# A change to a kernel

A Trainium2 kernel in raw Bass. Each change is traced through the code before it is run; then its result is given, and at the end why.

## The inputs

From the reference program:

~~~python
kernel_name = 'mk_decoder_preln_d1_seqx_r8_5bf762'
~~~

The reference program's inputs, by name, type and shape:

~~~text
x: float32 [32, 128, 128]
ctx_1024: float32 [32, 128, 128]
fside_Bx16xSxS2_0: float32 [32, 16, 128, 128]
fside_SxS2_0: float32 [128, 128]
mask_BxS2_bf0: bool [32, 128]
L0_attn_Wq: float32 [128, 128]
L0_attn_Wk: float32 [128, 128]
L0_attn_Wv: float32 [128, 128]
L0_attn_Wf: float32 [128, 256]
L0_attn_g_norm_w: float32 [32]
L0_attn_Wo: float32 [128, 128]
L0_xattn_Wq: float32 [128, 128]
L0_xattn_bq: float32 [128]
L0_xattn_Wk: float32 [128, 128]
L0_xattn_bk: float32 [128]
L0_xattn_Wv: float32 [128, 128]
L0_xattn_bv: float32 [128]
L0_xattn_Wo: float32 [128, 128]
L0_xattn_bo: float32 [128]
L0_ffn_wi: float32 [512, 128]
L0_ffn_bi: float32 [512]
L0_ffn_wo: float32 [128, 512]
L0_ffn_bo: float32 [128]
L0_ffn_lora_A: float32 [8, 16, 128]
L0_ffn_lora_B: float32 [8, 512, 16]
L0_ffn_gate_w: float32 [8, 128]
L0_ffn_gate_b: float32 [8]
~~~

## The kernel

This version passes the check below. Parts that the changes do not touch are left out, as marked.

~~~python
import concourse.bass as bass
from concourse import mybir
from contextlib import ExitStack
B, T, D = 32, 128, 128
GH, GK, GM = 4, 32, 64
XH, XD = 16, 8
XG = 4
NI = XH // XG
F, E, R = 512, 8, 16
FC = F // 128
PAIRS = B // 2
GROUP = 4
# ... lines 13 to 16 left out
def need(engine, semaphore, count):
    if isinstance(count, int) and count <= 0:
        return
    engine.wait_ge(semaphore, count)
# ... lines 21 to 27 left out
def decoder(nc, x, ctx_in, fside, amask, kmask, g_wq, g_wk, g_wv, g_wf, g_norm, g_wo,
# ... lines 29 to 33 left out
    with stack:
        def sb(name, shape, dt=fp32):
            return stack.enter_context(nc.sbuf_tensor(name, shape, dt))
# ... lines 37 to 39 left out
        ident = sb("ident", [128, 128])
        ones = sb("ones", [128, 128])
# ... lines 42 to 47 left out
        g_wqkf = sb("g_wqkf", [128, 512])
        g_wv_sb = sb("g_wv_sb", [128, 128])
        g_wo_raw = sb("g_wo_raw", [128, 128])
        g_wo_sb = sb("g_wo_sb", [128, 128])
        g_norm_col = sb("g_norm_col", [128, 1])
        mask_a = sb("mask_a", [128, 128])
        mask_b = sb("mask_b", [128, 128])
        tri_centred = sb("tri_centred", [128, 128])
        head_mask = sb("head_mask", [128, 2])
        same_head = sb("same_head", [128, 128])
        neg_mean = sb("neg_mean", [128, GROUP])
        lower = sb("lower", [128, GROUP])
        minus_one = sb("minus_one", [128, 2])
        slot_eps = sb("slot_eps", [128, 1])
        x_wT = sb("x_wT", [128, 4, 128])
        bq_raw = sb("bq_raw", [128, 1])
        bq_col = sb("bq_col", [128, 1])
        bk_col = sb("bk_col", [128, 1])
        bv_col = sb("bv_col", [128, 1])
        bv_wide = sb("bv_wide", [128, 128])
        bo_row = sb("bo_row", [1, 128])
        x_bias = sb("x_bias", [128, 128])
        in_head = sb("in_head", [128, XH])
        k_mask = sb("k_mask", [128, XG])
        half_mask = sb("half_mask", [128, 128])
        amask_sb = sb("amask_sb", [128, 128])
        kmask_sb = sb("kmask_sb", [128, B * 128], u8)
        la_raw = sb("la_raw", [128, 128])
        gw_raw = sb("gw_raw", [E, 128])
        woT = sb("woT", [128, FC, 128])
        laT = sb("laT", [128, 128])
        gwT = sb("gwT", [128, E])
        bi_col = sb("bi_col", [128, FC])
        neg_bi = sb("neg_bi", [128, FC])
        fbo_row = sb("fbo_row", [1, 128])
        twos = sb("twos", [1, 128])
        f_bias = sb("f_bias", [128, 128])
        gb_sb = sb("gb_sb", [128, E])
        before = sb("before", [128, E, E])
        P = sb("c_P", [128, 2, XH, 128])
        spare = P[:].rearrange("p q (n c) t -> p (q n) c t", c=FC)
        x_w_raw, wi_raw, lb_raw, wo_raw, bi_wide, lb_in = (spare[:, k, :, :] for k in range(6))
        HIGH, LOW = 0, 1
        PASSES = ((HIGH, HIGH), (HIGH, LOW), (LOW, HIGH))
        NT = GROUP * 128
        xs = sb("xs", [128, 2, 2, NT], fp32r)
# ... lines 94 to 100 stand in the diff
            n = 1
            for k in shape[1:]:
                n *= k
            part = shared[:, at[0]:at[0] + n]
            at[0] += n
            assert at[0] <= SHARED
            names = "abcde"[:len(shape) - 1]
            if len(names) == 1:
                return part
            return part.rearrange(f"p ({' '.join(names)}) -> p {' '.join(names)}", **dict(zip(names, shape[1:])))
        banks = stack.enter_context(nc.psum_tensor("banks", [128, 8, 512], fp32))
        s_x = [sem(f"x_loaded{i}") for i in range(6)]
        s_gw = sem("slot_weights_loaded")
        s_go = sem("slot_output_weights_loaded")
        s_xw = sem("cross_weights_loaded")
        s_fw = sem("expert_weights_loaded")
        s_lb = sem("lora_b_ordered")
        s_small = sem("small_weights_loaded")
        s_km = sem("key_mask_loaded")
        s_ident = sem("identity_made")
        s_masks = sem("slot_masks_made")
        s_const = sem("constants_made")
        s_passed = sem("waits_passed")
        s_cstep = sem("constant_step")
        s_wT = sem("weights_transposed")
        s_wcopy = sem("transposed_weights_copied")
        s_dconst = sem("vector_constants_made")
        x_d = x.rearrange("b t d -> t b d")
        out_d = out.rearrange("b t d -> t b d")
        X_PARTS = ((0, 2), (2, 4), (4, 8), (8, 16), (16, 24), (24, 32))
        def bank(i):
            return banks[:, i, :]
        def x_part(sp, i):
            lo, hi = X_PARTS[i]
            sp.dma_start(X[:, lo:hi, :], x_d[:, lo:hi, :]).then_inc(s_x[i], 16)
        def setup_sync(sp):
            x_part(sp, 0)
            for src, lo in ((g_wq, 0), (g_wk, 128), (g_wf, 256)):
                sp.dma_start(g_wqkf[:, lo:lo + src.shape[1]], src).then_inc(s_gw, 16)
            sp.dma_start(g_wv_sb[:], g_wv).then_inc(s_gw, 16)
            x_part(sp, 1)
            sp.dma_start(wi_raw, wi.rearrange("(c p) d -> p c d", p=128)).then_inc(s_fw, 16)
            sp.dma_start(lb_in.rearrange("p c k -> p (c k)").rearrange("p (e n) -> p e n", e=E),
                         lora_b.rearrange("e (p c) r -> p e (c r)", c=FC)).then_inc(s_fw, 16)
            sp.dma_start(wo_raw, wo.rearrange("d (c f) -> d c f", c=FC)).then_inc(s_fw, 16)
            sp.dma_start(la_raw[:], lora_a.rearrange("e r d -> (e r) d")).then_inc(s_fw, 16)
# ... lines 147 to 156 left out
                x_part(sp, i)
            sp.dma_start(kmask_sb[:], kmask.rearrange("b s -> (b s)")[None, :].broadcast_to([128, B * 128])).then_inc(s_km, 16)
        def setup_loads(act):
            for i, w in enumerate((x_wq, x_wk, x_wv, x_wo)):
                act.dma_start(x_w_raw[:, i, :], w).then_inc(s_xw, 16)
            for dst, src in ((bq_raw, x_bq), (bk_col, x_bk), (bv_col, x_bv)):
                act.dma_start(dst[:], src[:, None]).then_inc(s_xw, 16)
            act.dma_start(bo_row[:], x_bo[None, :]).then_inc(s_xw, 16)
            act.dma_start(amask_sb[:], amask).then_inc(s_xw, 16)
        GW, GO, XW, FW, SMALL = 16 * 4, 16 * 5, 16 * 9, 16 * 5, 16 * (FC + 2)
        pool_steps = [0]
        def pool_step(pool, ins):
            pool_steps[0] += 1
            ins.then_inc(s_cstep, 1)
            pool.wait_ge(s_cstep, pool_steps[0])
        def fill(pool, *tiles):
            for tile, value in tiles:
                pool_step(pool, nc.gpsimd.memset(tile[:], value))
        def keep(pool, m, op, base, pattern, per_partition, other=0.0):
            pool_step(pool, nc.gpsimd.affine_select(out=m[:], in_=m[:], compare_op=op, fill=other, base=base,
                                                    pattern=pattern, channel_multiplier=per_partition))
        def in_block(pool, m, heads, width):
            keep(pool, m, ALU.is_ge, 0, [[-width, heads]], 1)
            keep(pool, m, ALU.is_ge, width - 1, [[width, heads]], -1)
        def setup_identity(pool):
            fill(pool, (minus_half, -0.5), (minus_one, -1.0), (slot_eps, GK * EPS), (eps_tile, EPS), (ident, 0.0))
            keep(pool, ident, ALU.not_equal, 0, [[-1, 128]], 1, other=1.0)
            pool.sem_inc(s_ident, 1)
        def setup_slot_masks(pool):
            fill(pool, (tri_centred, 1.0 / GATE_DIV), (head_mask, 1.0), (same_head, 1.0), (mask_a, -float(GK) ** -0.5), (mask_b, -1.0))
            for m in (tri_centred, mask_a, mask_b):
                keep(pool, m, ALU.is_ge, 0, [[1, 128]], -1)
            pool_step(pool, nc.gpsimd.tensor_scalar(tri_centred[0:T // 2, :], tri_centred[0:T // 2, :], -1.0 / GATE_DIV, None,
                                                    ALU.add))
            for h in range(GH):
                columns = same_head[:, GK * h:GK * h + GK]
                keep(pool, columns, ALU.is_ge, -GK * h, [[0, GK]], 1)
                keep(pool, columns, ALU.is_ge, GK * h + GK - 1, [[0, GK]], -1)
            for g in range(2):
                rows = head_mask[64 * g:64 * g + 64, :]
                keep(pool, rows, ALU.is_ge, 0, [[-GK, 2]], 1)
                keep(pool, rows, ALU.is_ge, GK - 1, [[GK, 2]], -1)
            pool.sem_inc(s_masks, 1)
        def setup_lora(pool):
            pool.wait_ge(s_fw, FW)
# ... lines 202 to 209 stand in the diff
            for place, weight, unit in pieces:
                last = nc.tensor.transpose(place, weight, unit)
            last.then_inc(s_wT, 1)
        def setup_tensor_0(pe):
            pe.wait_ge(s_xw, XW)
            turn_weights((bank(6)[:, 128 * i:128 * i + 128], x_w_raw[:, i, :], ident[:]) for i in range(4))
        def setup_tensor_1(pe):
            pe.wait_ge(s_fw, FW)
            turn_weights((bank(7)[:, 128 * c:128 * c + 128], wi_raw[:, c, :], ident[:]) for c in range(FC))
            turn_weights(((bank(3)[:, 0:128], la_raw[:], ident[:]), (bank(3)[:, 128:128 + E], gw_raw[:], ident[0:E, 0:E])))
            turn_weights((bank(5)[:, 128 * c:128 * c + 128], wo_raw[:, c, :], ident[:]) for c in range(FC))
            pe.wait_ge(s_lb, 1)
            places = bank(4).rearrange("k (p c) -> k c p", c=FC)
            turn_weights((places[:, c, :], lb_raw[:, c, :], ident[:]) for c in range(FC))
        def setup_tensor_2(pe):
            pe.wait_ge(s_const, 1)
            pe.wait_ge(s_wcopy, 4)
            pe.wait_ge(s_dconst, 2)
            pe.wait_ge(s_small, SMALL)
            nc.tensor.matmul(bank(6)[:, 0:128], bv_wide[:], x_wT[:, 3, :], start=True, stop=False)
            nc.tensor.matmul(bank(6)[:, 0:128], ones[0:1, :], bo_row[:], start=False, stop=True)
            for c in range(FC):
                nc.tensor.matmul(bank(6)[:, 128:256], bi_wide[:, c, :], woT[:, c, :], start=(c == 0), stop=False)
            nc.tensor.matmul(bank(6)[:, 128:256], twos[:], fbo_row[:], start=False, stop=True).then_inc(s_wT, 1)
        def setup_vector_0(dve):
            dve.wait_ge(s_xw, XW)
            nc.vector.tensor_scalar(half_mask[:], amask_sb[:], 0.5, None, ALU.mult)
            nc.vector.tensor_scalar(bq_col[:], bq_raw[:], 0.5 * float(XD) ** -0.5, None, ALU.mult)
            nc.vector.tensor_copy(bv_wide[:], bv_col[:].broadcast_to([128, 128])).then_inc(s_dconst, 1)
            dve.wait_ge(s_small, SMALL)
            nc.vector.tensor_scalar(neg_bi[:], bi_col[:], -1.0, None, ALU.mult)
            nc.vector.tensor_copy(bi_wide, bi_col[:, :, None].broadcast_to([128, FC, 128])).then_inc(s_dconst, 1)
            dve.wait_ge(s_wT, 1)
            nc.vector.tensor_copy(x_wT[:].rearrange("p i d -> p (i d)"), bank(6)).then_inc(s_wcopy, 1)
            dve.wait_ge(s_wT, 2)
            nc.vector.tensor_copy(wi_s[:, HIGH, :], bank(7)).then_inc(s_wcopy, 1)
            dve.wait_ge(s_wT, 3)
            nc.vector.tensor_copy(laT[:], bank(3)[:, 0:128])
            nc.vector.tensor_copy(gwT[:], bank(3)[:, 128:128 + E]).then_inc(s_wcopy, 1)
        def setup_vector_1(dve):
            dve.wait_ge(s_wT, 4)
            nc.vector.tensor_copy(woT[:].rearrange("p i d -> p (i d)"), bank(5)).then_inc(s_wcopy, 1)
            dve.wait_ge(s_wT, 5)
            nc.vector.tensor_copy(lb_s[:, HIGH, :], bank(4)).then_inc(s_wcopy, 1)
            dve.wait_ge(s_wcopy, 2)
# ... lines 255 to 259 left out
            nc.vector.tensor_reduce(k_mask[:], in_head[:].rearrange("p (i j) -> p j i", j=XG), AX.X, ALU.add)
            nc.vector.tensor_scalar(g_wo_sb[:], g_wo_raw[:], g_norm_col[:], float(GK) ** 0.5, ALU.mult,
                                    ALU.mult).then_inc(s_dconst, 1)
# ... lines 263 to 292 left out
        G = {n: sem("g_" + n) for n in (
            "stats", "aggr", "vareps", "rstd", "lower", "neg", "xn", "xTp", "xT", "z", "abs", "exp1", "ln", "ls", "sig", "dec",
            "silu", "qbd", "csum", "eminus", "s", "sTp", "sT", "a", "am", "l", "vp", "v",
# ... lines 296 to 299 left out
        def inner(ap, n):
            return ap[:, :, None].broadcast_to([128, ap.shape[1], n])
        def gsa_tensor(pe, t, par, gate, turn, intra, mix, finish, ahead):
            def x_turned():
# ... lines 304 to 306 left out
                for b in range(2):
                    last = nc.tensor.transpose(bank(2)[:, 128 * b:128 * b + 128], xn[:, b, :], ident[:])
                last.then_inc(G["xTp"], 1)
            def queries_keys_gates():
                need(pe, G["xT"], t + 1)
                need(pe, G["silu"], t)
                both = xT[:, par, :, :].rearrange("p b t -> p (b t)")
                for w in range(2):
                    nc.tensor.matmul(bank(0)[:, 256 * w:256 * w + 256], g_wqkf[:, 128 * w:128 * w + 128], both, start=True, stop=True)
                for b in range(2):
                    last = nc.tensor.matmul(bank(1)[:, 256 * b:256 * b + 256], xT[:, par, b, :], g_wqkf[:, 256:512],
# ... lines 318 to 325 left out
            def values():
                p, q = t - 1, 1 - par
                need(pe, G["s"], p + 1)
                for b in range(2):
                    last = nc.tensor.matmul(bank(3)[:, 128 * b:128 * b + 128], xT[:, q, b, :], g_wv_sb[:], start=True, stop=True)
                last.then_inc(G["vp"], 1)
            def s_turned():
                p, q = t - 1, 1 - par
# ... lines 334 to 336 left out
                for b in range(2):
                    for c in range(2):
                        i = 2 * b + c
                        last = nc.tensor.transpose(bank(2)[:, 128 * i:128 * i + 128], sp_[:, q, b, 128 * c:128 * c + 128], ident[:])
                last.then_inc(G["sTp"], 1)
            def attention():
                p, q = t - 2, par
# ... lines 344 to 351 left out
            def slot_logits():
                p, q = t - 2, par
# ... lines 354 to 359 left out
            def weights_turned():
# ... lines 361 to 363 left out
                for b in range(2):
                    for c in range(2):
                        i = 2 * b + c
                        last = nc.tensor.transpose(bank(7)[:, 128 * i:128 * i + 128], pp[:, b, 128 * c:128 * c + 128], ident[:])
                last.then_inc(G["ppTp"], 1)
            def slot_mix():
                p, q = t - 3, 1 - par
# ... lines 371 to 380 left out
            def outputs():
                p, q = t - 3, 1 - par
# ... lines 383 to 403 left out
            if finish:
# ... lines 405 to 415 left out
            if turn:
                values()
# ... lines 418 to 421 left out
            if finish:
                project_out()
        def gsa_normalise(act, p):
            need(act, G["neg"], p + 1)
            need(act, G["xTp"], p)
            for b in range(2):
                last = nc.scalar.activation(xn[:, b, :], X[:, 2 * p + b, :] if isinstance(p, int) else
                                            X[:, bass.ds(2 * p + b, 1), :].rearrange("p a d -> p (a d)"),
                                            ACT.Identity, bias=neg_mean[:, b:b + 1], scale=rstd[:, b:b + 1])
            last.then_inc(G["xn"], 1)
        def gsa_scalar(act, t, par, gate, turn, intra, mix, finish, ahead):
            def x_turned():
                need(act, G["xTp"], t + 1)
                need(act, G["vp"], t - 1)
                nc.scalar.copy(xT[:, par, :, :], bank(2)[:, 0:256].rearrange("p (b t) -> p b t", b=2)).then_inc(G["xT"], 1)
# ... lines 437 to 440 left out
            def exps():
                need(act, G["abs"], t + 1)
                nc.scalar.activation(wk[:], wk[:], ACT.Exp, scale=-1.0).then_inc(G["exp1"], 1)
            def logs():
                need(act, G["exp1"], t + 1)
                nc.scalar.activation(wk[:], wk[:], ACT.Ln, bias=1.0).then_inc(G["ln"], 1)
            def sigmoids():
# ... lines 448 to 450 left out
                nc.scalar.activation(sg[:], LS[:, 0, :], ACT.Exp).then_inc(G["sig"], 1)
            def decays():
# ... lines 453 to 455 left out
                nc.scalar.activation(dec[:].rearrange("p b m -> p (b m)"), LS[:, 1, :], ACT.Exp, scale=1.0 / GATE_DIV).then_inc(G["dec"], 1)
            def decay_exps():
                p, q = t - 1, 1 - par
# ... lines 459 to 462 left out
                nc.scalar.activation(Ep[:, q, :, :], csum, ACT.Exp)
                nc.scalar.activation(csum, csum, ACT.Exp, scale=-1.0).then_inc(G["eminus"], 1)
            def s_turned():
                p, q = t - 1, 1 - par
                need(act, G["sTp"], p + 1)
                need(act, G["b"], p - 1)
                nc.scalar.copy(spT[:, q, :, :, :].rearrange("p b c t -> p (b c t)"), bank(2)).then_inc(G["sT"], 1)
            def slot_exps():
                need(act, G["shift"], t - 1)
                nc.scalar.activation(lg[:], lg[:], ACT.Exp).then_inc(G["p"], 1)
            def weights_turned():
                p, q = t - 3, 1 - par
                need(act, G["ppTp"], p + 1)
                need(act, G["b"], p - 1)
                nc.scalar.copy(ppT[:, q, :, :, :].rearrange("p b c t -> p (b c t)"), bank(7)).then_inc(G["ppT"], 1)
            def outputs():
                p, q = t - 3, 1 - par
                need(act, G["o"], p + 1)
                need(act, G["onT"], p - 1)
                nc.scalar.copy(un[:, q, :], bank(6)[:, 0:256]).then_inc(G["un"], 1)
            def root_logs():
# ... lines 484 to 486 left out
                nc.scalar.activation(rt[:], bank(2)[:, 0:256], ACT.Ln, bias=slot_eps[:, 0:1]).then_inc(G["rt"], 1)
            def roots():
# ... lines 489 to 491 left out
                nc.scalar.activation(rr[:], rt[:], ACT.Exp, scale=-0.5).then_inc(G["r"], 1)
# ... lines 493 to 496 left out
            if finish:
# ... lines 498 to 500 left out
            if finish:
# ... lines 502 to 526 left out
        def gsa_vector(dve, t, par, gate, turn, intra, mix, finish, ahead):
            def log_sigmoid():
                p = t
                need(dve, G["ln"], p + 1)
# ... lines 531 to 535 left out
            def silu():
                p, q = t - 1, 1 - par
                need(dve, G["sig"], p + 1)
                need(dve, G["a"], p - 1)
                nc.vector.tensor_tensor(qkT[:, q, :, :, :].rearrange("p w b t -> p (w b t)"), bank(0), sg[:],
                                        ALU.mult).then_inc(G["silu"], 1)
            def slots():
                p, q = t - 1, 1 - par
# ... lines 544 to 546 left out
                nc.vector.scalar_tensor_tensor(sp_[:, q, :, :].rearrange("p b m -> p (b m)"),
                                               dec[:].rearrange("p b m -> p (b m)"), 1.0, bank(3),
                                               ALU.subtract, ALU.mult).then_inc(G["s"], 1)
            def causal_attention():
# ... lines 551 to 553 left out
                nc.vector.tensor_tensor(Am[:], banks[:, 4:6, :].rearrange("p a (h t) -> p (a h) t", t=128),
                                        bc(mask_a[:], 2 * GH), ALU.mult).then_inc(G["am"], 1)
            def slot_logits():
                p, q = t - 2, par
                need(dve, G["l"], p + 1)
                lgp = bank(4).rearrange("p (h m) -> p h m", m=GM)
                nc.vector.tensor_tensor(lgp, lgp, Ep[:, q, :, :].rearrange("p b (h m) -> p (b h) m", m=GM), ALU.mult).then_inc(G["lgts"], 1)
            def slot_maxima():
# ... lines 562 to 567 left out
                nc.vector.tensor_tensor(lg[:], lgp, inner(mx[:], GM), ALU.subtract).then_inc(G["shift"], 1)
# ... lines 569 to 573 left out
            def slot_sums_inverted():
# ... lines 575 to 577 left out
                nc.vector.reciprocal(ri[:], rs[:]).then_inc(G["ri"], 1)
            def causal_mix():
# ... lines 580 to 582 left out
                nc.vector.tensor_tensor(Bm[:], banks[:, 6:8, :].rearrange("p a (h t) -> p (a h) t", t=128),
                                        bc(mask_b[:], 2 * GH), ALU.mult).then_inc(G["bm"], 1)
            def values():
                p, q = t - 1, 1 - par
                need(dve, G["vp"], p + 1)
                need(dve, G["o"], p - 1)
                nc.vector.tensor_copy(vS[:, q, :, :], bank(3)[:, 0:256].rearrange("p (b v) -> p b v", b=2)).then_inc(G["v"], 1)
# ... lines 590 to 611 left out
            if turn:
                values()
            if intra:
                slot_sums_inverted()
            if finish:
# ... lines 617 to 619 left out
        def gsa_rstd(pool, p):
# ... lines 621 to 623 left out
            nc.gpsimd.tensor_tensor(lower[:, 0:2], meanvar[:, 0:2, 0], minus_one[:, 0:2], ALU.mult).then_inc(G["lower"], 1)
# ... lines 625 to 630 left out
            nc.gpsimd.tensor_tensor(neg_mean[:, 0:2], lower[:, 0:2], rstd[:, 0:2], ALU.mult).then_inc(G["neg"], 1)
        def gsa_pool(pool, t, par, gate, turn, intra, mix, finish, ahead):
            def heads_apart():
                p, q = t - 1, 1 - par
# ... lines 635 to 638 left out
                nc.gpsimd.tensor_tensor(qbd[:, q, :, :, :], queries, heads, ALU.mult).then_inc(G["qbd"], 1)
            def squares():
                p, q = t - 3, 1 - par
                need(pool, G["un"], p + 1)
                need(pool, G["ss"], p)
                nc.gpsimd.tensor_tensor(sq[:], un[:, q, :], un[:, q, :], ALU.mult).then_inc(G["sq"], 1)
            def outputs_normalised():
                p, q = t - 4, par
                need(pool, G["r"], p + 1)
                need(pool, G["y"], p)
                nc.gpsimd.tensor_tensor(onT[:].rearrange("p b t -> p (b t)"), un[:, q, :], rr[:], ALU.mult).then_inc(G["onT"], 1)
            def slot_products():
                p, q = t - 2, par
                need(pool, G["p"], p + 1)
                need(pool, G["ppTp"], p)
                nc.gpsimd.tensor_tensor(pp[:].rearrange("p b m -> p (b m)"), lg[:].rearrange("p h m -> p (h m)"),
                                        Ep[:, q, :, :].rearrange("p b m -> p (b m)"), ALU.mult).then_inc(G["pe"], 1)
            def slot_weights():
                p = t - 2
                need(pool, G["pe"], p + 1)
                need(pool, G["ri"], p + 1)
                slots = pp[:].rearrange("p b (h m) -> p (b h) m", m=GM)
                nc.gpsimd.tensor_tensor(slots, slots, inner(ri[:], GM), ALU.mult).then_inc(G["pp"], 1)
            def roots_ahead():
                gsa_rstd(pool, t + 1)
            if ahead:
                roots_ahead()
            if finish:
                outputs_normalised()
            if intra:
                slot_products()
            if turn:
                heads_apart()
            if intra:
                slot_weights()
            if mix:
                squares()
        def gsa_peeled(tick, t):
            tick(t, t % 2, *(0 <= t - k < PAIRS for k in (0, 1, 2, 3, 4, -1)))
        def gsa_loop(engine, tick):
            with engine.Fori(6, PAIRS - 2, 2) as t:
                tick(t, 0, True, True, True, True, True, True)
                tick(t + 1, 1, True, True, True, True, True, True)
        ctxb = sb("c_ctx", [128, 2, 128])
        fs = sb("c_fside", [128, 2, XH, 128])
# ... lines 684 to 707 stand in the diff
        def x_tensor(pe, m, q, norm, project, scores, attend, finish):
            n = 2 * m + q
            o = 1 - q
            def all_scores():
                need(pe, C["q"], n + 2)
                need(pe, C["kbd"], n + 2)
                need(pe, C["tt"], 4 * n + 4)
                for i in range(NI):
                    rows = slice(32 * i, 32 * i + 32)
                    nc.tensor.matmul(bank(SCORE_BANKS[i]), qx[rows, o, :], kbd[rows, o, :, :].rearrange("p j s -> p (j s)"),
                                     start=True, stop=True).then_inc(C["sc"], 1)
            def inputs_turned():
                need(pe, C["xn"], n + 3)
                need(pe, s_ctx[q], 16 * (m + 2))
                need(pe, C["x2"], n - 1)
# ... lines 723 to 736 stand in the diff
                else:
                    need(pe, C["x2"], n - 1)
                    need(pe, C["v"], min(n + 1, B))
                if finish:
# ... lines 741 to 747 stand in the diff
                if i == 1:
                    need(pe, C["ptA"], n)
                else:
                    need(pe, C["ptD"], 3 * n + max(0, i - 1))
                for j in range(XG):
                    last = nc.tensor.transpose(bank(2 + i % 2)[:, 128 * j:128 * j + 128], P[:, q, XG * i + j, :], ident[:])
                last.then_inc(C["pt"], 1)
# ... lines 755 to 774 stand in the diff
            if project:
                queries_keys()
            if finish:
                mix_values()
            if attend:
                weights_turned(2)
            if scores or finish:
                outputs_values()
            if attend:
                weights_turned(3)
        def x_scalar(act, m, q, norm, project, scores, attend, finish):
            n = 2 * m + q
            o = 1 - q
# ... lines 788 to 801 stand in the diff
                nc.scalar.activation(qx[:, q, :], bank(0)[:, 0:128], ACT.Identity, bias=bq_col[:],
# ... lines 803 to 812 stand in the diff
                nc.scalar.copy(PTs[:, q, 3, :], bank(3)).then_inc(C["ptA"], 1)
            if attend:
# ... lines 815 to 830 stand in the diff
            n = 2 * m + q + k
            return X[:, n, :] if isinstance(n, int) else X[:, bass.ds(n, 1), :].rearrange("p a d -> p (a d)")
        def x_vector(dve, m, q, norm, project, scores, attend, finish):
            n = 2 * m + q
            o = 1 - q
            def score(i):
                need(dve, C["fm"], n + 2)
                need(dve, C["pt"], 4 * n - 3 + i)
                hold(dve, C["sc"], 4 * n + i + 5, s_passed)
                for j in range(XG):
                    h = XG * i + j
                    last = nc.vector.tensor_tensor_reduce(out=P[:, o, h, :], in0=bank(SCORE_BANKS[i])[:, 128 * j:128 * j + 128],
                                                          in1=fm[:, o, h, :], scale=-2.0, scalar=3.0e38, op0=ALU.add,
                                                          op1=ALU.min, accum_out=mn[:, o, h:h + 1])
                last.then_inc(C["tt"], 1)
            def statistics():
                need(dve, C["xn"], n + 3)
                need(dve, C["aggr"], n + 3)
                nc.vector.bn_stats(stats[:, 0, :], x_row(m, q, 3)).then_inc(C["stats"], 1)
            def aggregates():
                need(dve, C["vareps"], n + 3)
                hold(dve, C["stats"], n + 4, s_passed)
                nc.vector.bn_aggr(meanvar[:, 0, :], stats[:, 0, :]).then_inc(C["aggr"], 1)
            def normalise():
                need(dve, C["rstd"], n + 4)
                need(dve, C["Tp"], n + 3)
                nc.vector.tensor_scalar(xn2[:], x_row(m, q, 3), meanvar[:, 0, 0:1], rstd[:, 0:1],
                                        ALU.subtract, ALU.mult).then_inc(C["xn"], 1)
            def masks():
                need(dve, C["fm"], n + 2)
                km = kmask_sb[:, bass.ds((n + 2) * T, T)]
# ... lines 862 to 889 stand in the diff
                statistics()
                aggregates()
            if scores:
                score(0)
            if attend:
                weights_turned(0)
            if scores:
                score(1)
            if attend:
                weights_turned(1)
            if scores:
                score(2)
            if finish:
                outputs()
            if scores:
# ... lines 905 to 917 stand in the diff
            n = 2 * m + q
            def output_bias():
                need(pool, C["xn"], n + 3)
                nc.gpsimd.tensor_tensor(x_row(m, q, 2), x_row(m, q, 2), x_bias[:], ALU.add).then_inc(C["xbias"], 1)
            def roots():
                need(pool, C["aggr"], n + 4)
                need(pool, C["rstd"], n + 3)
                nc.gpsimd.tensor_tensor(vareps[:, 0:1], meanvar[:, 0, 1:2], eps_tile[:, 0:1], ALU.add).then_inc(C["vareps"], 1)
                need(pool, C["vareps"], n + 4)
                need(pool, C["xn"], n + 3)
                nc.gpsimd.tensor_tensor(rstd[:, 0:1], vareps[:, 0:1], minus_half[:, 0:1], ALU.pow).then_inc(C["rstd"], 1)
            def biases():
                need(pool, C["cm"], n + 3)
                need(pool, s_fs[q], 32 * (m + 2))
                need(pool, C["tt"], 4 * n + 4)
                nc.gpsimd.tensor_tensor(fm[:, q, :, :], fs[:, q, :, :], bc(cm[:], XH), ALU.add).then_inc(C["fm"], 1)
            def keys_apart():
                need(pool, C["k"], n + 3)
                need(pool, C["sc"], 4 * n + 4)
                nc.gpsimd.tensor_tensor(kbd[:, q, :, :], bc(kx[:], XG), inner(k_mask[:], 128), ALU.mult).then_inc(C["kbd"], 1)
            if project:
                output_bias()
                biases()
                keys_apart()
            if norm:
                roots()
        def x_peeled(step, n):
            step(n // 2, n % 2, *(0 <= n + k < B for k in (3, 2, 1, 0, -1)))
        def x_loop(engine, step):
            with engine.Fori(1, B // 2 - 2, 1) as m:
                step(m, 0, True, True, True, True, True)
                step(m, 1, True, True, True, True, True)
        def x_loads(sp):
            def load(m, q):
                n = 2 * m + q
                need(sp, C["Tp"], n - 1)
                sp.dma_start(ctxb[:, q, :], ctx_in[bass.ds(n, 1)].rearrange("o s d -> (o s) d")).then_inc(s_ctx[q], 16)
                need(sp, C["fm"], n - 1)
                bias = fside[bass.ds(n, 1)].rearrange("o h t s -> (o t) h s")
                for half in range(2):
                    rows = slice(64 * half, 64 * half + 64)
                    sp.dma_start(fs[rows, q, :, :], bias[rows, :, :]).then_inc(s_fs[q], 16)
            load(0, 0)
            load(0, 1)
            with sp.Fori(1, B // 2, 1) as m:
# ... lines 963 to 970 left out
        ex = carve([128, GROUP, E])
# ... lines 972 to 986 left out
        M = {n: sem("f_" + n) for n in (
            "stats", "aggr", "vareps", "rstd", "xn", "Tp", "xT", "lg", "up", "uT", "l0", "mx", "sh", "ex", "fl", "gt", "eq",
            "eq2", "sum", "rank", "top", "et", "num", "den", "rden", "vs", "hot1", "hot", "hp", "um", "i1", "r1", "i2", "h",
            "y", "out", "bias", "added",
            "x_high", "x_low", "u_high", "u_low")}
        s_out = [sem(f"stored{i}") for i in range(2)]
        def f_tensor(pe, m, q, norm, route, expert):
            t = 2 * m + q
            def x_turned():
                need(pe, M["xn"], t + 1)
                need(pe, M["uT"], t)
                for b in range(GROUP):
                    last = nc.tensor.transpose(bank(1)[:, 128 * b:128 * b + 128], xn3[:, b, :], ident[:])
# ... lines 1000 to 1010 left out
            def choices_turned():
                need(pe, M["hot"], t + 1)
                need(pe, M["um"], t)
                for w in range(2):
                    for b in range(GROUP):
                        last = nc.tensor.transpose(bank(5 + w)[:, 128 * b:128 * b + 128], hot[:, w, b, :], ident[:])
# ... lines 1017 to 1062 left out
        def f_scalar(act, m, q, norm, route, expert):
            t = 2 * m + q
            p = t - 1
            def relu(c):
                need(act, M["i1"], FC * p + c + 1)
                need(act, M["h"], FC * (p - 1) + c + 1)
                nc.scalar.activation(r1[:, c, :], bank(2 + c % 2), ACT.Relu, bias=bi_col[:, c:c + 1]).then_inc(M["r1"], 1)
            def x_turned():
                need(act, M["Tp"], t + 1)
                need(act, M["x_low"], t - 1)
                nc.scalar.copy(xT3[:, q, :], bank(1)).then_inc(M["xT"], 1)
            def x_high():
                need(act, M["xT"], t + 1)
                need(act, M["i1"], FC * (t - 1))
                nc.scalar.copy(xs[:, q, HIGH, :], xT3[:, q, :]).then_inc(M["x_high"], 1)
            def lora_inner():
                need(act, M["up"], t + 1)
                need(act, M["u_low"], t)
                nc.scalar.copy(uT[:], bank(1)).then_inc(M["uT"], 1)
                need(act, M["uT"], t + 1)
                need(act, M["um"], t)
                nc.scalar.copy(us[:, HIGH, :], uT[:]).then_inc(M["u_high"], 1)
            def gate_exps():
                need(act, M["sh"], t + 1)
                need(act, M["den"], t)
                nc.scalar.activation(ex[:], lgt[:], ACT.Exp).then_inc(M["ex"], 1)
# ... lines 1089 to 1102 left out
        def f_vector(dve, m, q, norm, route, expert):
# ... lines 1104 to 1120 left out
            def normalise():
# ... lines 1122 to 1124 left out
                for b in range(GROUP):
                    last = nc.vector.tensor_scalar(xn3[:, b, :], src[:, b, :], meanvar[:, b, 0:1], rstd[:, b:b + 1],
                                                   ALU.subtract, ALU.mult)
                last.then_inc(M["xn"], 1)
            def logits():
# ... lines 1130 to 1133 left out
                step(nc.vector.tensor_tensor(lgt[:], lgt[:], inner(rmx[:], E), ALU.subtract), "sh")
            def ranks():
                need(dve, M["ex"], t + 1)
# ... lines 1137 to 1141 left out
                flat = before[:].rearrange("p e j -> p (e j)")[:, None, :].broadcast_to([128, GROUP, E * E])
                tf = ties[:].rearrange("p b e j -> p b (e j)")
                step(nc.vector.tensor_tensor(tf, tf, flat, ALU.mult), "eq2")
# ... lines 1145 to 1147 left out
            def choices():
                need(dve, M["rank"], t + 1)
                need(dve, M["hp"], t)
                wide = inner(rank[:], R)
# ... lines 1152 to 1155 left out
            def gates():
                step(nc.vector.tensor_scalar(top[:], rank[:], 2.0, None, ALU.is_lt), "top")
                step(nc.vector.tensor_tensor(top[:], top[:], ex[:].rearrange("p b e -> p (b e)"), ALU.mult), "et")
                nc.vector.tensor_reduce(num[:], top[:].rearrange("p (b e) -> p b e", e=E), AX.X, ALU.add).then_inc(M["num"], 1)
                step(nc.vector.tensor_reduce(den[:], ex[:], AX.X, ALU.add), "den")
                step(nc.vector.reciprocal(rden[:], den[:]), "rden")
                need(dve, M["num"], t + 1)
                need(dve, M["out"], t - 1)
                need(dve, M["bias"], t - 1)
                nc.vector.tensor_tensor(vs[:, q, :], num[:], rden[:], ALU.mult).then_inc(M["vs"], 1)
            def chosen_inner():
# ... lines 1167 to 1169 left out
                for w in range(2):
                    for part in (HIGH, LOW):
                        last = nc.vector.tensor_tensor(um[:, q, w, part, :], bank(5 + w), us[:, part, :], ALU.mult)
# ... lines 1173 to 1178 left out
            def add_to_stream():
# ... lines 1180 to 1183 left out
                for b in range(GROUP):
                    last = nc.vector.scalar_tensor_tensor(y3[:, o, b, :], bank(7)[:, 128 * b:128 * b + 128], vs[:, o, b:b + 1],
                                                          old[:, b, :], ALU.mult, ALU.add)
# ... lines 1187 to 1209 left out
        def f_pool(pool, m, q, norm, route, expert):
# ... lines 1211 to 1224 left out
            def output_bias():
                need(pool, M["vs"], t + 1)
                need(pool, M["added"], t)
                nc.gpsimd.tensor_tensor(gated_bias[:], bc(f_bias[:], GROUP), inner(vs[:, q, :], 128), ALU.mult).then_inc(M["bias"], 1)
                need(pool, M["bias"], t + 1)
# ... lines 1230 to 1342 left out
        def _(dve):
# ... lines 1344 to 1384 left out
            dve.wait_ge(C["x2"], 2 * GROUP)
# ... lines 1386 to 1390 left out
            dve.wait_ge(C["x2"], B)
# ... lines 1392 to 1396 left out
        def _(pe):
# ... lines 1398 to 1436 left out
            pe.wait_ge(C["tt"], 4 * B)
            f_peeled(experts, 0)
            x_peeled(cross, B)
            pe.wait_ge(C["x2"], B)
# ... lines 1441 to 1448 left out
def kernel(**inputs):
# ... lines 1450 to 1459 left out
    out = nc.dram_tensor("out_dram", (B, T, D), _mybir.dt.float32, kind="ExternalOutput").ap()
# ... lines 1461 to 1463 left out
~~~

## The check

Each version is built for the chip and then run in the instruction-level simulator with its race detector on. The run must end, and the outputs must be finite and agree with the reference within bounds. A version can fail by a data race, a semaphore race, a deadlock, NaN or inf, wrong values, a read of memory that it has not written, or a refusal by the build. The simulator fills memory that was never written with NaN and refuses most reads of bytes that still belong to an earlier tile. The race detector takes semaphore waits and drains, with what follows from them, as order. Queue order serves between TensorE's matmuls and transposes, except in the row-tile case below; on another engine it does not order a compute instruction's write after an earlier compute instruction's read, whatever the distance. It also counts as data races, when nothing orders them, two engines on one PSUM bank and 32-partition quadrant, reads included; two matmuls from different row tiles of one tiling mode into one bank and quadrant; and two Pool instructions in which different Q7 cores both read or both write the same 16 partitions, the cores being counted from each operand's start partition. A wait on an engine's compute instruction covers its earlier compute instructions. Most reads of SBUF or PSUM bytes last written under another tensor's name are refused, padding included.

## Change 1, to the kernel above

~~~diff
--- before.py
+++ after.py
@@ -94,7 +94,7 @@
         um = sb("um", [128, 2, 2, 2, NT], fp32r)
         wi_s = sb("wi_s", [128, 2, F], fp32r)
         lb_s = sb("lb_s", [128, 2, F], fp32r)
-        SHARED = 20736
+        SHARED = 18432
         shared = sb("shared", [128, SHARED])
         at = [0]
         def carve(shape):
@@ -202,8 +202,9 @@
             nc.gpsimd.tensor_copy(lb_raw.rearrange("p c (e r) -> p c e r", r=R),
                                   lb_in.rearrange("p c k -> p (c k)").rearrange("p (e c r) -> p c e r", e=E, c=FC)).then_inc(s_lb, 1)
         def setup_constants(pool):
-            fill(pool, (ones, 1.0), (twos, 2.0), (vp, 0.0), (in_head, 1.0), (before, 1.0))
+            fill(pool, (ones, 1.0), (twos, 2.0), (vp, 0.0), (head_ones, 0.0), (in_head, 1.0), (before, 1.0))
             keep(pool, before, ALU.is_gt, 0, [[1, E], [-1, E]], 0)
+            pool_step(pool, nc.gpsimd.memset(head_ones[:].rearrange("p (j w) -> p j w", j=XG)[:, :, 0:XD], 1.0))
             in_block(pool, in_head, XH, XD)
             pool.sem_inc(s_const, 1)
         def turn_weights(pieces):
@@ -684,24 +685,22 @@
         fm = sb("c_bias", [128, 2, XH, 128])
         cm = sb("c_cm", [128, 128])
         xn2 = sb("c_xn", [128, 128])
-        cT = sb("c_cT", [128, 2, 128])
+        xcT = sb("c_xcT", [128, 2, 2, 128])
         qx = sb("c_q", [128, 2, 128])
         kx = sb("c_k", [128, 128])
         VPAD = XG * (32 + XD)
         vp = sb("c_vpad", [128, 2, NI * VPAD])
         mn = sb("c_min", [128, 2, XH])
-        rsx = sb("c_sum", [128, 2, XH])
+        head_ones = sb("c_ones", [128, VPAD])
         at[0] = late
         kbd = carve([128, 2, XG, 128])
         PTs = carve([128, 2, NI, 512])
-        xT2 = carve([128, 128])
-        rx = carve([128, XH, XD])
-        RT = carve([128, 128])
+        log_den = carve([128, 128])
+        inv_den = carve([128, 128])
         oTs = carve([128, 128])
-        rc = carve([128, XH])
         C = {n: sem("c_" + n) for n in (
             "stats", "aggr", "vareps", "rstd", "xn", "xbias", "Tp", "T", "qkp", "q", "k", "kbd", "cm", "fm",
-            "sc", "tt", "ex", "rc", "rx", "Rp", "RT", "pt", "ptD", "ptA", "pv", "oT", "yv", "v", "x2")}
+            "sc", "tt", "ex", "ln", "rc", "pt", "ptD", "ptA", "pv", "oT", "yv", "v", "x2")}
         s_ctx = [sem(f"c_ctx_loaded{i}") for i in range(2)]
         s_fs = [sem(f"c_fside_loaded{i}") for i in range(2)]
         SCORE_BANKS = (1, 4, 5, 6)
@@ -723,14 +722,11 @@
                 need(pe, C["v"], n + 1)
                 nc.tensor.transpose(bank(0)[:, 0:128], xn2[:], ident[:])
                 nc.tensor.transpose(bank(0)[:, 128:256], ctxb[:, q, :], ident[:]).then_inc(C["Tp"], 1)
-            def reciprocals_turned():
-                need(pe, C["rx"], n)
-                need(pe, C["oT"], n - 1)
-                nc.tensor.transpose(bank(7)[:, 0:128], rx[:].rearrange("p h d -> p (h d)"), ident[:]).then_inc(C["Rp"], 1)
             def queries_keys():
                 need(pe, C["T"], n + 3)
-                nc.tensor.matmul(bank(0)[:, 0:128], x_wT[:, 0, :], xT2[:], start=True, stop=True)
-                nc.tensor.matmul(bank(0)[:, 128:256], x_wT[:, 1, :], cT[:, q, :], start=True, stop=True).then_inc(C["qkp"], 1)
+                for w in range(2):
+                    last = nc.tensor.matmul(bank(0)[:, 128 * w:128 * w + 128], x_wT[:, w, :], xcT[:, q, w, :], start=True, stop=True)
+                last.then_inc(C["qkp"], 1)
             def outputs_values():
                 if project:
                     need(pe, C["k"], n + 3)
@@ -741,7 +737,7 @@
                     need(pe, C["oT"], n)
                     last = nc.tensor.matmul(bank(0)[:, 0:128], oTs[:], x_wT[:, 3, :], start=True, stop=True)
                 if scores:
-                    last = nc.tensor.matmul(bank(0)[:, 128:256], cT[:, o, :], x_wT[:, 2, :], start=True, stop=True)
+                    last = nc.tensor.matmul(bank(0)[:, 128:256], xcT[:, o, 1, :], x_wT[:, 2, :], start=True, stop=True)
                 last.then_inc(C["yv"], 1)
             def weights_turned(i):
                 need(pe, C["ex"], 4 * n + i + 1)
@@ -755,20 +751,19 @@
             def mix_values():
                 need(pe, C["ptD"], 3 * n)
                 need(pe, C["ptA"], n)
-                need(pe, C["RT"], n)
                 need(pe, C["v"], n)
-                for j in range(XG):
-                    for i in range(NI):
-                        last = nc.tensor.matmul(bank(7)[32 * i:32 * i + 32, 0:128],
-                                                vp[:, o, VPAD * i + 32 * j:VPAD * i + 32 * j + 32],
-                                                PTs[:, o, i, 128 * j:128 * j + 128], start=(j == 0), stop=(j == XG - 1))
+                need(pe, C["oT"], n - 1)
+                for w in range(2):
+                    for j in range(XG):
+                        for i in range(NI):
+                            block = vp[:, o, VPAD * i + 32 * j:VPAD * i + 32 * j + 32] if w == 0 else head_ones[:, 32 * j:32 * j + 32]
+                            last = nc.tensor.matmul(bank(7)[32 * i:32 * i + 32, 128 * w:128 * w + 128], block,
+                                                    PTs[:, o, i, 128 * j:128 * j + 128], start=(j == 0), stop=(j == XG - 1))
                 last.then_inc(C["pv"], 1)
             if scores:
                 all_scores()
             if project:
                 inputs_turned()
-            if finish:
-                reciprocals_turned()
             if attend:
                 weights_turned(0)
                 weights_turned(1)
@@ -788,14 +783,12 @@
             def exps(batch, par, i):
                 need(act, C["tt"], 4 * batch + i + 1)
                 for h in range(XG * i, XG * i + XG):
-                    last = nc.scalar.activation(P[:, par, h, :], P[:, par, h, :], ACT.Exp, bias=mn[:, par, h:h + 1], scale=-1.0,
-                                                accum_out=rsx[:, par, h:h + 1])
+                    last = nc.scalar.activation(P[:, par, h, :], P[:, par, h, :], ACT.Exp, bias=mn[:, par, h:h + 1], scale=-1.0)
                 last.then_inc(C["ex"], 1)
             def inputs_turned():
                 need(act, C["Tp"], n + 3)
                 need(act, C["yv"], n + 1)
-                nc.scalar.copy(xT2[:], bank(0)[:, 0:128])
-                nc.scalar.copy(cT[:, q, :], bank(0)[:, 128:256]).then_inc(C["T"], 1)
+                nc.scalar.copy(xcT[:, q, :, :].rearrange("p w t -> p (w t)"), bank(0)[:, 0:256]).then_inc(C["T"], 1)
             def queries_keys():
                 need(act, C["qkp"], n + 3)
                 need(act, C["sc"], 4 * n + 4)
@@ -803,10 +796,18 @@
                                      scale=0.5 * float(XD) ** -0.5).then_inc(C["q"], 1)
                 need(act, C["kbd"], n + 2)
                 nc.scalar.activation(kx[:], bank(0)[:, 128:256], ACT.Identity, bias=bk_col[:]).then_inc(C["k"], 1)
-            def reciprocals_turned():
-                need(act, C["Rp"], n)
+            def denominators():
+                need(act, C["pv"], n)
+                need(act, C["rc"], n - 1)
+                nc.scalar.activation(log_den[:], bank(7)[:, 128:256], ACT.Ln).then_inc(C["ln"], 1)
+                need(act, C["ln"], n)
                 need(act, C["oT"], n - 1)
-                nc.scalar.copy(RT[:], bank(7)[:, 0:128]).then_inc(C["RT"], 1)
+                nc.scalar.activation(inv_den[:], log_den[:], ACT.Exp, scale=-1.0).then_inc(C["rc"], 1)
+            def values():
+                need(act, C["yv"], n + 2)
+                need(act, C["pv"], n)
+                dst = vp[:, o, :].rearrange("p (i j w) -> p i j w", i=NI, j=XG)[:, :, :, 0:XD]
+                nc.scalar.copy(dst, bank(0)[:, 128:256].rearrange("p (i j d) -> p i j d", i=NI, j=XG)).then_inc(C["v"], 1)
             def weights_turned():
                 need(act, C["pt"], 4 * n + 4)
                 need(act, C["pv"], n - 1)
@@ -815,16 +816,17 @@
                 exps(n, q, 1)
             if project:
                 inputs_turned()
-            if finish:
-                reciprocals_turned()
             if attend:
                 exps(n, q, 2)
             if project:
                 queries_keys()
+            if finish:
+                denominators()
             if attend:
                 exps(n, q, 3)
             if scores:
                 exps(n + 1, o, 0)
+                values()
             if attend:
                 weights_turned()
         def x_row(m, q, k):
@@ -862,28 +864,17 @@
                 nc.vector.scalar_tensor_tensor(cm[:], km, -3.0e38, half_mask[:], ALU.mult, ALU.add).then_inc(C["cm"], 1)
             def outputs():
                 need(dve, C["pv"], n)
+                need(dve, C["rc"], n)
                 need(dve, C["yv"], n + 1)
-                nc.vector.tensor_tensor(oTs[:], bank(7)[:, 0:128], RT[:], ALU.mult).then_inc(C["oT"], 1)
+                nc.vector.tensor_tensor(oTs[:], bank(7)[:, 0:128], inv_den[:], ALU.mult).then_inc(C["oT"], 1)
             def weights_turned(i):
                 need(dve, C["pt"], 4 * n + i + 1)
                 need(dve, C["pv"], n - 1)
                 nc.vector.tensor_copy(PTs[:, q, i, :], bank(2 + i % 2)).then_inc(C["ptD"], 1)
-            def reciprocals():
-                need(dve, C["ex"], 4 * n + 4)
-                nc.vector.reciprocal(rc[:], rsx[:, q, :]).then_inc(C["rc"], 1)
-            def reciprocals_spread():
-                need(dve, C["rc"], n + 1)
-                need(dve, C["Rp"], n)
-                nc.vector.tensor_copy(rx[:], inner(rc[:], XD)).then_inc(C["rx"], 1)
             def add_to_stream():
                 need(dve, C["yv"], n + 2)
                 need(dve, C["xbias"], n)
                 nc.vector.tensor_tensor(x_row(m, q, -1), bank(0)[:, 0:128], x_row(m, q, -1), ALU.add).then_inc(C["x2"], 1)
-            def values():
-                need(dve, C["yv"], n + 2)
-                need(dve, C["pv"], n)
-                dst = vp[:, o, :].rearrange("p (i j w) -> p i j w", i=NI, j=XG)[:, :, :, 0:XD]
-                nc.vector.tensor_copy(dst, bank(0)[:, 128:256].rearrange("p (i j d) -> p i j d", i=NI, j=XG)).then_inc(C["v"], 1)
             if project:
                 masks()
             if norm:
@@ -905,13 +896,8 @@
                 score(3)
             if attend:
                 weights_turned(2)
-            if scores:
-                values()
             if finish:
                 add_to_stream()
-            if attend:
-                reciprocals()
-                reciprocals_spread()
             if norm:
                 normalise()
         def x_pool(pool, m, q, norm, project, scores, attend, finish):
~~~

### Trace

1. Diff, in order.
   - `SHARED` goes from 20736 to 18432 floats.
   - `setup_constants` fills `head_ones` with 0, then writes 1.0 in columns `0:XD` of each `w` group.
   - `xcT` [128,2,2,128] replaces `xT2` and `cT`. `rsx`, `rx`, `RT`, `rc` go; `head_ones` [128,160], `log_den` and `inv_den` come. Semaphores `rx`, `Rp`, `RT` go and `ln` comes; `rc` is reused by ScalarE.
   - PE: `reciprocals_turned` goes. `mix_values` gains a second group into bank 7 columns 128:256, loses its `RT` wait and gains `oT` n-1.
   - ScalarE: `accum_out` goes, one copy fills `xcT`, `denominators` comes (bank 7, `ln`, `rc`), and `values` moves here (bank 0, `vp`, `C["v"]`).
   - VectorE: `outputs` multiplies by `inv_den` after `rc`. The reciprocals and `values` leave; `add_to_stream` stays.

2. Is the `SHARED` assert met? The cross part now carves 1024 + 4096 + 3·128 = 5504 floats after `late`. Before it carved 5648, counting `rx` 128 and `rc` 16. `late` and most expert carves are left out, so the sum cannot be formed. No printed line shows an overflow, and the total SBUF use falls.

3. Are the `head_ones` values right? `VPAD` = 4·40 = 160, and `(j w)` with w = 40 puts ones at 40j to 40j+7. Block j takes 32j to 32j+31, so the ones sit at offset 8j: 0, 8, 16, 24. Row 8j+d of quadrant i receives the sum over s for head 4i+j, matching the layout of the value product. Each Pool step waits on `s_cstep`, `s_const` follows, and `setup_tensor_2` waits for `s_const` on PE. The bytes are therefore written under their own name before PE uses them.

4. Do the two accumulation groups in bank 7 damage each other? For one quadrant i, w = 0 runs j = 0..3 to its end before w = 1, j = 0 issues `start`. Per the Trainium skill's page on PSUM, `first_mm` clears the bits over the bank and the written quadrants, not the data. The finished w = 0 sums survive, and nothing accumulates on them again. All operands use 128 rows, so there is one row tile.

5. Are the bank 7 readers ordered? At step n = 1 PE raises `pv` to 1. ScalarE waits `pv` 1, reads columns 128:256 for `Ln` and raises `ln` to 1; then `Exp` raises `rc` to 1. VectorE's `outputs` waits `need(dve, C["rc"], n)`, so its read of columns 0:128 starts after the ScalarE read has completed. PE's next write at n = 2 waits `oT` 1, which follows both reads. The wait closes this pair.

6. Can `denominators` yield NaN? The exponent is shifted by the row minimum of the negated scores, so one term is 1 and the sum lies in [1, 128]. Ln and Exp are finite there. `log_den` is rewritten after `rc` n-1, and `inv_den` after `oT` n-1.

7. Is `xcT` overwritten too early? At step n ScalarE writes parity q after `yv` n+1. That increment belongs to the previous step's `outputs_values`, which read `xcT[:, o, 1, :]` of the same parity. The earlier query and key matmuls precede it on PE. It holds.

8. Is there a deadlock from `values` on ScalarE? At step n it waits `yv` n+2. PE's `outputs_values` needs `oT` n, which needs `rc` n, which needs `pv` n. `denominators` stands before `exps(n, q, 3)` and `values` on ScalarE, and PE's `mix_values` needs `v` n from an earlier step. No cycle appears.

9. What else reads bank 0 while `values` does? On ScalarE: `need(act, C["yv"], n + 2)`, `need(act, C["pv"], n)`, then a copy from `bank(0)[:, 128:256]`. On VectorE, `add_to_stream`: `need(dve, C["yv"], n + 2)`, `need(dve, C["xbias"], n)`, then `tensor_tensor` from `bank(0)[:, 0:128]`. Both read all four quadrants of bank 0. Formerly both ran on VectorE.

10. Does any chain order the two? Take n = 1, the first step with both `scores` and `finish`. PE writes both halves and raises `yv` to 3.
   - VectorE reaches `add_to_stream` after `weights_turned(2)`, which waits `pt` 7; PE issues that transpose before `outputs_values`. Its remaining waits are `yv` 3 and `xbias` 1, a Pool increment from an earlier step.
   - ScalarE reaches `values` after `exps(2, 0, 0)`, which waits `tt` 9, raised by `score(0)` of this VectorE step, before `add_to_stream`. Its remaining waits are `yv` 3 and `pv` 1.
   - `values` waits on no `x2`, and `add_to_stream` waits on no `v`. Later ScalarE work waits `pt` 8, which does not order the copy already issued.
   
   So one `yv` value releases both reads, with nothing between them.

11. Does it count, given disjoint columns and reads only? The PSUM page of the Trainium skill says any two different engines on one bank and quadrant collide, ScalarE read with VectorE read and disjoint columns included. The check counts it as a data race too. The loop repeats the pair: n = 60 releases both at `yv` 62. At n = 31, the last step with `scores` and `finish` both in range would be n = 30, since `n + 1 < B` = 32; n = 60 does not exist, and the middle trip is rather n = 16, both at `yv` 18.

12. PE's next write of bank 0 is safe from `values`: it waits `v` n+1, and `x2` n-1 in its own step. The `vp` write waits `pv` n, after the last reader of that parity.

13. Weighing: arithmetic, bank 7 and the waits for the new buffers hold. The unordered pair on bank 0 exists from n = 1 on every schedule as a missing order. A space refusal cannot be established from the printed lines. The forecast is a data race: ScalarE `values` against VectorE `add_to_stream` on PSUM bank 0.

Verdict before the run: it fails with a data race (chance of passing: 4 in 100).

### Result

The version failed with a data race.

~~~text
PsumBankConflict: PSUM bank conflict (core 0): DVE READ(banks) and the earlier Activation READ(banks) both use PSUM bank 0, partitions 0-31, and nothing orders them: the earlier instruction is Activation instruction #319 and engine DVE is only synchronized with Activation instructions through #310.
Prior Instruction I-1364 : ACT TensorCopy wait:S[c_pv]>=1 out=[dt.float32@c_vpad_set:[[1280, 128], [40, 16], [1, 8]]] in=[dt.float32@banks_set+128:[[4096, 128], [1, 128]]]  update:S[c_v]++1
Current Instruction I-2514 : DVE TensorTensor wait:S[c_xbias]>=1 out=[dt.float32@X_set:[[4096, 128], [1, 128]]] in=[dt.float32@banks_set:[[4096, 128], [1, 128]], dt.float32@X_set:[[4096, 128], [1, 128]]] op=AluOpType.add  update:S[c_x2]++1
~~~

## Trying a fix

Steps 9 and 10 found it: ACT I-1364, waiting `c_pv` 1, is `values`; DVE I-2514, waiting `c_xbias` 1, is `add_to_stream` at n = 1. DVE knows Activation only through #310, not #319. `add_to_stream` must wait for the `v` increment of #319 wherever `scores` holds.

~~~diff
--- before.py
+++ after.py
@@ -875,4 +875,6 @@
                 need(dve, C["yv"], n + 2)
                 need(dve, C["xbias"], n)
+                if scores:
+                    need(dve, C["v"], n + 2)
                 nc.vector.tensor_tensor(x_row(m, q, -1), bank(0)[:, 0:128], x_row(m, q, -1), ALU.add).then_inc(C["x2"], 1)
             if project:
~~~

`values` first runs at n = -1, so step n raises `v` to n + 2 and the wait orders both bank 0 reads. At n = 31 and 32 `values` is absent, and the guard drops the wait. `values` needs `tt`, `yv` and `pv`, all obtainable before `add_to_stream`, so no cycle appears. PE's `x2` wait holds back the next pair. The remaining risk is a second fault in left-out phases that share the carved space. Chance of passing: 86 in 100.

The patched version passed the check.

The run confirms that a `v` wait of n + 2 orders the pair and opens no second fault in the simulator; the patched version was not run on a chip. It cures the fault and gives up the overlap of the two reads. It also holds `add_to_stream`, and the VectorE work behind it, until ScalarE has finished what stands before `values`, such as `exps(n, q, 3)` and `exps(n + 1, o, 0)`. "`add_to_stream` must wait" is too strong: `need(act, C["x2"], n)` in ScalarE's `values` would order them as well, in the other direction.

## Why change 1 failed

The rule comes from the check and the message: two engines in one PSUM bank and quadrant need an order, even for reads, and disjoint columns do not help. Before the change both reads ran on VectorE, so no second engine took part.

A chip would be harmed if the reads overlap: the Trainium skill's PSUM page measured ScalarE-read against VectorE-read raising `PSUM_COLLISION`, mostly with wrong data for the readers.

The trace in hindsight. Steps 9 to 11 decided it: one release, two engines, one bank, and no chain between them.

Step 11 is false in "The loop repeats the pair: n = 60 releases both at `yv` 62". With B = 32, `scores` needs n + 1 < 32, so the last step with both reads is n = 30, at `yv` 32. The step partly corrects itself. Its "the middle trip is rather n = 16" is false too: `Fori(1, B // 2 - 2, 1)` runs m = 1 to 13, so the middle trip is m = 7, with n = 14 and 15. Step n = 16 does exist, and there both waits are for `yv` 18.

Step 2 rested on `late` and the expert carves, which are left out. The patched version keeps `SHARED = 18432`, which settles that space doubt. It also keeps `head_ones`, the second bank 7 group and `denominators`, so what steps 3 to 6 concluded is borne out in the simulator.

To carry over. When a move puts one of two PSUM accesses on another engine, check whether the two share a bank and quadrant. If they do, look for a chain of waits that orders them, even for two reads or disjoint columns. One semaphore value that releases both is a sign that the chain may be missing.
